# A change to a kernel

A Trainium2 kernel in Tile for eight cores. Each change is traced through the code before it is run; then its result is given, and at the end why.

## The inputs

From the reference program:

~~~python
kernel_name = 'mk_adaln_ffn_d2_seqx_r8_296993'
~~~

The reference program's inputs, by name, type and shape, before any split over the cores:

~~~text
x: bfloat16 [32, 32, 512]
cond_128: bfloat16 [32, 128]
fside_S_0: bfloat16 [32]
L0_cond_weight: bfloat16 [32, 8, 9]
L0_cond_c_weight: bfloat16 [32, 128]
L0_ffn_w_gate: bfloat16 [8, 170, 64]
L0_ffn_w_up: bfloat16 [8, 170, 64]
L0_ffn_w_down: bfloat16 [8, 64, 170]
L1_cond_W0: bfloat16 [128, 128]
L1_cond_b0: bfloat16 [128]
L1_cond_W1: bfloat16 [128, 128]
L1_cond_b1: bfloat16 [128]
L1_cond_W2: bfloat16 [128, 8]
L1_cond_b2: bfloat16 [8]
L1_cond_weight: bfloat16 [8, 32, 32, 1]
L1_cond_bias_k: bfloat16 [8, 32]
L1_ffn_gate_w: bfloat16 [32, 512]
L1_ffn_expert_w: bfloat16 [32, 512, 512]
L1_ffn_expert_b: bfloat16 [32, 512]
~~~

## The kernel

This version passes the check below. Lines that stand in the diff are not repeated here, as marked.

~~~python
import numpy as np
import ml_dtypes
from concourse import bass, mybir
F32 = mybir.dt.float32
BF = mybir.dt.bfloat16
U32 = mybir.dt.uint32
AF = mybir.ActivationFunctionType
ALU = mybir.AluOpType
AX = mybir.AxisListType
GROUPS = [list(range(8))]
CAP = 32
# ... lines 12 to 20 stand in the diff
    tr = [(1, 2, 3), (1, 4, 5), (1, 7, 6), (2, 4, 6), (2, 5, 7), (3, 4, 7), (3, 6, 5)]
    s = np.zeros((8, 8), np.float32)
    s[0, :] = 1.0
    for i in range(1, 8):
        s[i, i] = 1.0
        s[i, 0] = -1.0
    for a, b, c in tr:
        for p, q, r in ((a, b, c), (b, c, a), (c, a, b)):
            s[q, r] = 1.0
            s[p, r] = -1.0
    return s
S = _signs()
def _variants():
    out = []
    for a in range(4):
        pats, idx = [], []
        for k in range(8):
            p = (S[2 * a, k], S[2 * a + 1, k])
            if p not in pats:
                pats.append(p)
            idx.append(pats.index(p))
# ... lines 42 to 465 stand in the diff
~~~

## The check

Each version is built for the chip and then run in the instruction-level simulator with its race detector on. The run must end, and the outputs must be finite and agree with the reference within bounds. A version can fail by a data race, a semaphore race, a deadlock, NaN or inf, wrong values, a read of memory that it has not written, or a refusal by the build. The simulator fills memory that was never written with NaN and refuses most reads of bytes that still belong to an earlier tile. Tile gives a tile its slot at its first write; tiles of one tag take their slots in the order in which the code first writes them, while other ready work may be reordered; a deadlock over slots is found when the kernel is built. The race detector takes semaphore waits and drains, with what follows from them, as order. Queue order serves between TensorE's matmuls and transposes, except in the row-tile case below; on another engine it does not order a compute instruction's write after an earlier compute instruction's read, whatever the distance. It also counts as data races, when nothing orders them, two engines on one PSUM bank and 32-partition quadrant, reads included; two matmuls from different row tiles of one tiling mode into one bank and quadrant; and two Pool instructions in which different Q7 cores both read or both write the same 16 partitions, the cores being counted from each operand's start partition. A wait on an engine's compute instruction covers its earlier compute instructions. Most reads of SBUF or PSUM bytes last written under another tensor's name are refused, padding included.

## Change 1, to the kernel above

~~~diff
--- before.py
+++ after.py
@@ -12,9 +12,13 @@
 NW = 8 * 170 * 64
 def input_shard_spec():
     ax = ("core_a", "core_b", "hbm")
+    pair = ("core_a", "core_b")
     return {
         "x": (ax, None, None),
         "cond_128": (ax, None),
+        "L0_ffn_w_gate": (pair, "hbm", None),
+        "L0_ffn_w_up": (pair, "hbm", None),
+        "L0_ffn_w_down": (pair, None, "hbm"),
         "L1_ffn_expert_w": (ax, None, None),
     }
 def _signs():
@@ -42,424 +46,528 @@
         out.append((pats, idx))
     return out
 VAR = _variants()
+_COLS = {}
 def _consts():
     p = np.arange(128)
-    ident = np.eye(128)
-    m8 = (p[:, None] // 8 == p[None, :] // 8).astype(np.float32)
-    m32 = (p[:, None] // 32 == np.arange(4)[None, :]).astype(np.float32)
-    tri = (p[:, None] <= p[None, :]).astype(np.float32)
     sg = np.zeros((128, 16))
     for a in range(4):
         for v, (s0, s1) in enumerate(VAR[a][0]):
             sg[:64, a * 4 + v] = s0
             sg[64:, a * 4 + v] = s1
-    io = np.broadcast_to(np.arange(1, 33)[None, :], (128, 32))
-    ones = np.ones((128, 128))
-    return np.concatenate([ident, m8, m32, tri, sg, io, ones], 1).astype(ml_dtypes.bfloat16)
+    parts = {
+        "m8": p[:, None] // 8 == p[None, :] // 8,
+        "rep8": (p[:, None] == p[None, :] % 8),
+        "ident": np.eye(128),
+        "ones": np.ones((128, 128)),
+        "m32": p[:, None] // 32 == np.arange(4)[None, :],
+        "sgn": sg,
+        "pm": np.broadcast_to(np.array([1.0, -1.0, 1.0, -1.0])[None, :], (128, 4)),
+        "io0": np.broadcast_to(np.arange(0, 32)[None, :], (128, 32)),
+        "io1": np.broadcast_to(np.arange(1, 33)[None, :], (128, 32)),
+        "tri": p[:, None] <= p[None, :],
+    }
+    at, cols = 0, []
+    for name, v in parts.items():
+        v = np.asarray(v, np.float32)
+        _COLS[name] = (at, at + v.shape[1])
+        at += v.shape[1]
+        cols.append(v)
+    return np.concatenate(cols, 1).astype(ml_dtypes.bfloat16)
+def _down_blocks(i, kap):
+    j0 = i & 1
+    want = [(j0, S[i, 2 * kap]), (1 - j0, S[i, 2 * kap + 1])]
+    have = [(0, 1), (1, 1), (0, -1), (1, -1), (0, 1), (1, 1), (0, -1)]
+    for f in range(7):
+        for l in range(f + 1, 7):
+            if have[f] == want[0] and have[l] == want[1]:
+                return f, l + 1, l - f
+    raise AssertionError
 def kernel(tc, ins, outs):
     nc = tc.nc
     out = outs[0]
     V, A, G, T, SY = nc.vector, nc.scalar, nc.gpsimd, nc.tensor, nc.sync
+    ET = mybir.EngineType
     cn = _consts()
     NCN = cn.shape[1]
     table = nc.inline_tensor(cn, name="consts")
     with tc.sbuf_pool(name="sb", bufs=1) as sb, tc.psum_pool(name="ps", bufs=8) as ps:
         def pt(shape=(128, 512), dt=F32):
             return ps.tile(list(shape), dt, name="pt", tag="pt")
-        C = sb.tile([128, NCN], BF, name="C")
-        ident = C[:, 0:128]
-        m8 = C[:, 128:256]
-        m32 = C[:, 256:260]
-        tri = C[:, 260:388]
-        sgn = C[:, 388:404]
-        iot = C[:, 404:436]
-        ones = C[:, 436:564]
-        onesf = sb.tile([128, 128], F32, name="onesf")
-        V.memset(onesf[:], 1.0)
-        xp = sb.tile([128, 520], BF, name="xp")
-        V.memset(xp[:, 0:4], 0.0)
-        V.memset(xp[:, 516:520], 0.0)
-        cw0 = sb.tile([32, 72], BF, name="cw0")
-        wg = sb.tile([85, 8, 2, 64], BF, name="wg")
-        wu = sb.tile([85, 8, 2, 64], BF, name="wu")
-        wd = sb.tile([128, 4, 170], BF, name="wd")
+        def ptb():
+            return pt((128, 1024), BF)
+        def st(shape, dt=BF, name=None):
+            return sb.tile(list(shape), dt, name=name)
+        C = st([128, NCN], name="C")
+        K = {n: C[:, a:b] for n, (a, b) in _COLS.items()}
+        ident, ones, iot0, iot1 = K["ident"], K["ones"], K["io0"], K["io1"]
+        wgu = st([85, 2, 2, 64], name="wgu")
+        wd = st([128, 85], name="wd")
+        xp = st([128, 520], name="xp")
+        wcv = st([8, 32, 9], name="wcv")
+        SY.dma_start(out=wgu[:, 0], in_=ins["L0_ffn_w_gate"].rearrange("j o d -> o j d"))
+        A.dma_start(out=wgu[:, 1], in_=ins["L0_ffn_w_up"].rearrange("j o d -> o j d"))
+        SY.dma_start(out=wd[:], in_=ins["L0_ffn_w_down"].rearrange("j d h -> (j d) h"))
+        A.dma_start(out=wcv[:], in_=ins["L0_cond_weight"].rearrange("o c t -> c o t"))
         SY.dma_start(out=C[:], in_=table[:, :])
-        SY.dma_start(out=cw0[:], in_=ins["L0_cond_weight"].rearrange("o c t -> o (c t)"))
-        SY.dma_start(out=xp[:, 4:516], in_=ins["x"].rearrange("n c l -> (n c) l"))
-        A.dma_start(out=wg[:], in_=ins["L0_ffn_w_gate"].rearrange("j (p q) d -> p j q d", q=2))
-        A.dma_start(out=wu[:], in_=ins["L0_ffn_w_up"].rearrange("j (p q) d -> p j q d", q=2))
-        A.dma_start(out=wd[:], in_=ins["L0_ffn_w_down"].rearrange("j d h -> (j d) h").rearrange("(c p) h -> p c h", p=128))
-        cd = sb.tile([4, 128], BF, name="cd")
-        ccw = sb.tile([32, 128], BF, name="ccw")
-        fs = sb.tile([1, 32], BF, name="fs")
-        W0 = sb.tile([128, 128], BF, name="W0")
-        W1 = sb.tile([128, 128], BF, name="W1")
-        W2 = sb.tile([128, 8], BF, name="W2")
-        b0 = sb.tile([128, 1], BF, name="b0")
-        b1 = sb.tile([128, 1], BF, name="b1")
-        b2 = sb.tile([1, 8], BF, name="b2")
-        wc = sb.tile([8, 32, 4, 32], BF, name="wc")
-        bk = sb.tile([8, 32], BF, name="bk")
-        gw = sb.tile([32, 512], BF, name="gw")
-        eb = sb.tile([32, 512], BF, name="eb")
+        A.dma_start(out=xp[:, 4:516], in_=ins["x"].rearrange("n c l -> (n c) l"))
+        cd = st([4, 128], name="cd")
+        ccw = st([32, 128], name="ccw")
+        fs = st([1, 32], name="fs")
+        W0 = st([128, 128], name="W0")
+        W1 = st([128, 128], name="W1")
+        W2 = st([128, 8], name="W2")
+        b0 = st([128, 1], name="b0")
+        b1 = st([128, 1], name="b1")
+        b2 = st([1, 8], name="b2")
+        wc = st([8, 32, 4, 32], name="wc")
+        bk = st([8, 32], name="bk")
+        gw = st([32, 512], name="gw")
+        eb = st([32, 512], name="eb")
         SY.dma_start(out=cd[:], in_=ins["cond_128"][:, :])
         SY.dma_start(out=ccw[:], in_=ins["L0_cond_c_weight"][:, :])
-        SY.dma_start(out=fs[:], in_=ins["fside_S_0"][:].unsqueeze(0))
         SY.dma_start(out=W0[:], in_=ins["L1_cond_W0"][:, :])
         SY.dma_start(out=b0[:], in_=ins["L1_cond_b0"][:].unsqueeze(1))
+        SY.dma_start(out=fs[:], in_=ins["fside_S_0"][:].unsqueeze(0))
         SY.dma_start(out=W1[:], in_=ins["L1_cond_W1"][:, :])
         SY.dma_start(out=b1[:], in_=ins["L1_cond_b1"][:].unsqueeze(1))
         SY.dma_start(out=W2[:], in_=ins["L1_cond_W2"][:, :])
         SY.dma_start(out=b2[:], in_=ins["L1_cond_b2"][:].unsqueeze(0))
+        SY.dma_start(out=bk[:], in_=ins["L1_cond_bias_k"][:, :])
         for n in range(4):
-            G.dma_start(out=wc[:, :, n, :], in_=ins["L1_cond_weight"].rearrange("k o i u -> k o (i u)"))
-        SY.dma_start(out=bk[:], in_=ins["L1_cond_bias_k"][:, :])
+            SY.dma_start(out=wc[:, :, n, :], in_=ins["L1_cond_weight"].rearrange("k o i u -> k o (i u)"))
         SY.dma_start(out=gw[:], in_=ins["L1_ffn_gate_w"][:, :])
+        ew = [st([128, 4, 512], name=f"ew{e}") for e in range(4)]
+        for e in range(4):
+            for hf in range(2):
+                SY.dma_start(
+                    out=ew[e][:, hf * 2 : hf * 2 + 2, :],
+                    in_=ins["L1_ffn_expert_w"][e, hf * 256 : (hf + 1) * 256, :].rearrange("(c p) d -> p c d", p=128),
+                )
         SY.dma_start(out=eb[:], in_=ins["L1_ffn_expert_b"][:, :])
-        ew = [sb.tile([128, 4, 512], BF, name=f"ew{e}") for e in range(4)]
-        for e in range(4):
-            SY.dma_start(out=ew[e][:], in_=ins["L1_ffn_expert_w"][e].rearrange("(c p) d -> p c d", p=128))
-        wt = sb.tile([128, 9, 128], BF, name="wt")
-        cw3 = cw0[:].rearrange("o (c t) -> o t c", t=9)
-        wrep = sb.tile([32, 9, 16, 8], BF, name="wrep")
-        V.tensor_copy(wrep[:, 0:5], cw3[:, 0:5].unsqueeze(2).to_broadcast([32, 5, 16, 8]))
-        G.tensor_copy(wrep[:, 5:9], cw3[:, 5:9].unsqueeze(2).to_broadcast([32, 4, 16, 8]))
-        for t0 in range(0, 9, 4):
-            n = min(4, 9 - t0)
-            p = pt()
-            for t in range(n):
-                T.matmul(
-                    p[:, t * 128 : (t + 1) * 128],
-                    lhsT=wrep[:, t0 + t].rearrange("o r c -> o (r c)"),
-                    rhs=ident[0:32, 0:32].unsqueeze(1).to_broadcast([32, 4, 32]),
-                    start=True,
-                    stop=True,
-                )
-            V.tensor_tensor(
-                wt[:, t0 : t0 + n, :],
-                p[:, 0 : n * 128].rearrange("p (t f) -> p t f", t=n),
-                m8.unsqueeze(1).to_broadcast([128, n, 128]),
-                ALU.mult,
-            )
-        p = pt((128, 1024), BF)
-        T.transpose(p[:, 0:4], cd[:], ident[0:4, 0:4])
-        T.transpose(p[:, 4:36], ccw[:], ident[0:32, 0:32])
-        cT = sb.tile([128, 36], BF, name="cT")
-        V.tensor_copy(cT[:], p[:, 0:36])
-        cr = sb.tile([128, 4, 32], BF, name="cr")
+        with tc.manual_schedule(engines={ET.PE, ET.Activation, ET.DVE}):
+            _body(tc, nc, ins, out, locals())
+def _body(tc, nc, ins, out, env):
+    V, A, G, T, SY = nc.vector, nc.scalar, nc.gpsimd, nc.tensor, nc.sync
+    sb, st, pt, ptb, K = env["sb"], env["st"], env["pt"], env["ptb"], env["K"]
+    ident, ones, iot0, iot1 = K["ident"], K["ones"], K["io0"], K["io1"]
+    wgu, wd, xp, wcv = env["wgu"], env["wd"], env["xp"], env["wcv"]
+    cd, ccw, fs, W0, W1, W2 = (env[n] for n in ("cd", "ccw", "fs", "W0", "W1", "W2"))
+    b0, b1, b2, wc, bk, gw, eb, ew = (env[n] for n in ("b0", "b1", "b2", "wc", "bk", "gw", "eb", "ew"))
+    onesf = st([128, 128], F32, name="onesf")
+    acc = st([128, 3], F32, name="acc")
+    V.memset(acc[:], 0.0)
+    V.memset(onesf[:], 1.0 / NW)
+    V.memset(xp[:, 0:4], 0.0)
+    V.memset(xp[:, 516:520], 0.0)
+    warm = st([128, 512], name="warm")
+    V.memset(warm[:], 0.0)
+    p = pt()
+    for _ in range(5):
+        T.matmul(p[:], lhsT=warm[:, 0:128], rhs=warm[:], start=True, stop=True)
+    V.tensor_reduce(acc[0:85, 0:2], wgu[:].rearrange("p m j d -> p m (j d)"), axis=AX.X, op=ALU.add, apply_absolute_value=True)
+    V.tensor_reduce(acc[:, 2:3], wd[:], axis=AX.X, op=ALU.add, apply_absolute_value=True)
+    accs = st([128, 8, 3], F32, name="accs")
+    with tc.collective(replica_groups=GROUPS, shared_outs=[accs[:]], sems=1) as cc:
+        inc = cc.remote_dma_broadcast_einops(accs[:], acc[:], remote_sem=cc.sems[0], repeat="R p f -> S p R f")
+        cc.wait_inc(cc.sems[0], inc, acquire=[accs[:]])
+    wt = st([128, 9, 128], name="wt")
+    wv = wcv[:].rearrange("c o t -> c t o")
+    def conv_w(t0, n):
+        p = pt()
+        T.matmul(
+            p[:, 0 : n * 128],
+            lhsT=K["rep8"][0:8, :],
+            rhs=wv[:, t0 : t0 + n, :].unsqueeze(2).to_broadcast([8, n, 4, 32]),
+            start=True,
+            stop=True,
+        )
         V.tensor_tensor(
-            cr[:],
-            cT[:, 0:4].unsqueeze(2).to_broadcast([128, 4, 32]),
-            cT[:, 4:36].unsqueeze(1).to_broadcast([128, 4, 32]),
+            wt[:, t0 : t0 + n, :],
+            p[:, 0 : n * 128].rearrange("p (t f) -> p t f", t=n),
+            K["m8"].unsqueeze(1).to_broadcast([128, n, 128]),
             ALU.mult,
         )
-        fsr = sb.tile([1, 128], BF, name="fsr")
-        V.tensor_copy(fsr[:].rearrange("p (n c) -> p n c", n=4), fs[:].unsqueeze(1).to_broadcast([1, 4, 32]))
-        tot = {}
-        def absmean(name, raw, rows):
-            acc = sb.tile([128, 1], F32, name="acc" + name)
-            V.memset(acc[:], 0.0)
-            V.tensor_reduce(acc[0:rows, :], raw, axis=AX.X, op=ALU.add, apply_absolute_value=True)
-            p = pt()
-            T.matmul(p[:, 0:1], lhsT=onesf[:], rhs=acc[:], start=True, stop=True)
-            sc = sb.tile([128, 3], F32, name="sc" + name)
-            V.tensor_scalar(sc[:, 0:1], p[:, 0:1], 1.0 / NW, None, ALU.mult)
-            V.tensor_scalar(sc[:, 1:2], p[:, 0:1], 0.5 / NW, None, ALU.mult)
-            V.tensor_scalar(sc[:, 2:3], p[:, 0:1], -0.5 / NW, None, ALU.mult)
-            tot[name] = sc
-        tern = {}
-        for name, raw in (("g", wg), ("u", wu)):
-            absmean(name, raw[:].rearrange("p j q d -> p (j q d)"), 85)
-            sc = tot[name]
-            hi = sb.tile([85, 8, 2, 64], BF, name="hi" + name)
-            lo = sb.tile([85, 8, 2, 64], BF, name="lo" + name)
-            V.tensor_scalar(hi[:], raw[:], sc[0:85, 1:2], None, ALU.is_gt)
-            V.tensor_scalar(lo[:], raw[:], sc[0:85, 2:3], None, ALU.is_lt)
-            tt = sb.tile([85, 2, 4, 3, 64], BF, name="t" + name)
-            h5 = hi[:].rearrange("p (b j) q d -> p b j q d", j=2)
-            l5 = lo[:].rearrange("p (b j) q d -> p b j q d", j=2)
-            for q in range(2):
-                V.tensor_tensor(tt[:, q, :, 0:2, :], h5[:, :, :, q, :], l5[:, :, :, q, :], ALU.subtract)
-                V.tensor_copy(tt[:, q, :, 2, :], tt[:, q, :, 0, :])
-            tern[name] = tt
-        absmean("d", wd[:].rearrange("p c h -> p (c h)"), 128)
-        sc = tot["d"]
-        hid = sb.tile([128, 4, 170], BF, name="hid")
-        lod = sb.tile([128, 4, 170], BF, name="lod")
-        td = sb.tile([128, 4, 170], BF, name="td")
-        V.tensor_scalar(hid[:], wd[:], sc[:, 1:2], None, ALU.is_gt)
-        V.tensor_scalar(lod[:], wd[:], sc[:, 2:3], None, ALU.is_lt)
-        V.tensor_tensor(td[:], hid[:], lod[:], ALU.subtract)
-        fin = sb.tile([128, 1], F32, name="fin")
-        V.tensor_tensor(fin[:], tot["u"][:, 0:1], tot["d"][:, 0:1], ALU.mult)
-        U = sb.tile([128, 8, 4, 85], BF, name="U")
-        for m0 in range(0, 8, 2):
-            p = pt((128, 1024), BF)
-            pv = p[:, 0 : 8 * 86].rearrange("p (g c) -> p g c", c=86)
-            for mm in range(2):
-                for mi, mat in enumerate("gu"):
-                    for q in range(2):
-                        src = tern[mat][:, q, (m0 + mm) // 2, mm : mm + 2, :]
-                        T.transpose(pv[:, mm * 4 + mi * 2 + q, 0:85], src.rearrange("p j d -> p (j d)"), ident[0:85, 0:85])
-            A.copy(U[:, m0 : m0 + 2, :, :].rearrange("p m g c -> p (m g) c"), pv[:, :, 0:85])
-        tdT = sb.tile([85, 2, 2, 512], BF, name="tdT")
-        for q in range(2):
-            p = pt((128, 1024), BF)
-            for c in range(4):
-                T.transpose(
-                    p[0:85, c * 128 : (c + 1) * 128],
-                    td[:, c, :].rearrange("p (h q) -> p q h", q=2)[:, q, :],
-                    ident,
-                )
-            V.tensor_copy(tdT[:, 0, q, :], p[0:85, 0:512])
-            V.tensor_scalar(tdT[:, 1, q, :], p[0:85, 0:512], -1.0, None, ALU.mult)
-        xs = sb.tile([128, 4, 4, 128], BF, name="xs")
-        for a in range(4):
-            p = pt()
-            for t in range(9):
-                T.matmul(p[:, 0:128], lhsT=xp[:, a * 128 + t : a * 128 + t + 128], rhs=wt[:, t, :], start=(t == 0), stop=False)
-            T.matmul(p[:, 0:128], lhsT=ones, rhs=cr[:].rearrange("p n c -> p (n c)"), start=False, stop=False)
-            T.matmul(p[:, 0:128], lhsT=ones[0:1, :], rhs=fsr[:], start=False, stop=True)
-            nv = len(VAR[a][0])
+    conv_w(0, 4)
+    p = ptb()
+    T.transpose(p[:, 0:4], cd[:], ident[0:4, 0:4])
+    T.transpose(p[:, 4:36], ccw[:], ident[0:32, 0:32])
+    cT = st([128, 36], name="cT")
+    V.tensor_copy(cT[:], p[:, 0:36])
+    b01 = st([128, 2], F32, name="b01")
+    p = pt()
+    T.matmul(p[:, 0:24], lhsT=onesf[:], rhs=accs[:].rearrange("p r f -> p (r f)"), start=True, stop=True)
+    sc = st([128, 3], F32, name="sc")
+    V.tensor_reduce(sc[:], p[:, 0:24].rearrange("p (r f) -> p f r", f=3), axis=AX.X, op=ALU.add)
+    hi = st([85, 2, 128], name="hi")
+    lo = st([85, 2, 128], name="lo")
+    tt = st([85, 2, 3, 64], name="tt")
+    for m in range(2):
+        raw = wgu[:, m].rearrange("p j d -> p (j d)")
+        V.tensor_scalar(hi[:, m], raw, 2.0, sc[0:85, m : m + 1], ALU.mult, ALU.is_gt)
+        V.tensor_scalar(lo[:, m], raw, -2.0, sc[0:85, m : m + 1], ALU.mult, ALU.is_gt)
+    V.tensor_tensor(tt[:, :, 0:2, :].rearrange("p m j d -> p m (j d)"), hi[:], lo[:], ALU.subtract)
+    V.tensor_tensor(tt[:, :, 2, :], hi[:, :, 0:64], lo[:, :, 0:64], ALU.subtract)
+    p = ptb()
+    pv = p[:, 0 : 4 * 86].rearrange("p (g c) -> p g c", c=86)
+    for par in range(2):
+        for m in range(2):
+            T.transpose(pv[:, par * 2 + m, 0:85], tt[:, m, par : par + 2, :].rearrange("p j d -> p (j d)"), ident[0:85, 0:85])
+    us = st([128, 340], name="us")
+    V.tensor_copy(us[:].rearrange("p (g c) -> p g c", g=4), pv[:, :, 0:85])
+    hd = st([128, 85], name="hd")
+    ld = st([128, 85], name="ld")
+    td = st([128, 85], name="td")
+    V.tensor_scalar(hd[:], wd[:], 2.0, sc[:, 2:3], ALU.mult, ALU.is_gt)
+    V.tensor_scalar(ld[:], wd[:], -2.0, sc[:, 2:3], ALU.mult, ALU.is_gt)
+    V.tensor_tensor(td[:], hd[:], ld[:], ALU.subtract)
+    p = ptb()
+    T.transpose(p[0:85, 0:128], td[:], ident)
+    ds = st([85, 512], name="ds")
+    V.tensor_tensor(
+        ds[:].rearrange("p (v f) -> p v f", v=4),
+        p[0:85, 0:128].unsqueeze(1).to_broadcast([85, 4, 128]),
+        K["pm"][0:85, :].unsqueeze(2).to_broadcast([85, 4, 128]),
+        ALU.mult,
+    )
+    U = st([128, 8, 340], name="U")
+    D = st([85, 8, 448], name="D")
+    with tc.collective(replica_groups=GROUPS, shared_outs=[U[:], D[:]], sems=2) as cc:
+        inc = cc.remote_dma_broadcast_einops(U[:], us[:], remote_sem=cc.sems[0], repeat="R p f -> S p R f")
+        inc2 = cc.remote_dma_broadcast_einops(D[:], ds[:, 0:448], remote_sem=cc.sems[1], repeat="R p f -> S p R f")
+        cc.wait_inc(cc.sems[0], inc, acquire=[U[:]])
+        cc.wait_inc(cc.sems[1], inc2, acquire=[D[:]])
+    fin = st([128, 1], F32, name="fin")
+    V.tensor_tensor(fin[:], sc[:, 1:2], sc[:, 2:3], ALU.mult)
+    conv_w(4, 4)
+    conv_w(8, 1)
+    V.tensor_copy(b01[:, 0:1], b0[:])
+    V.tensor_copy(b01[:, 1:2], b1[:])
+    cr = st([128, 4, 32], name="cr")
+    V.tensor_tensor(
+        cr[:],
+        cT[:, 0:4].unsqueeze(2).to_broadcast([128, 4, 32]),
+        cT[:, 4:36].unsqueeze(1).to_broadcast([128, 4, 32]),
+        ALU.mult,
+    )
+    fsr = st([1, 128], name="fsr")
+    V.tensor_copy(fsr[:].rearrange("p (n c) -> p n c", n=4), fs[:].unsqueeze(1).to_broadcast([1, 4, 32]))
+    xs = st([128, 4, 4, 128], name="xs")
+    crf = cr[:].rearrange("p n c -> p (n c)")
+    def conv(a, on_act):
+        p = pt()
+        for t in range(9):
+            T.matmul(p[:, 0:128], lhsT=xp[:, a * 128 + t : a * 128 + t + 128], rhs=wt[:, t, :], start=(t == 0), stop=False)
+        T.matmul(p[:, 0:128], lhsT=ones, rhs=crf, start=False, stop=False)
+        T.matmul(p[:, 0:128], lhsT=ones[0:1, :], rhs=fsr[:], start=False, stop=True)
+        nv = len(VAR[a][0])
+        if on_act:
+            for v in range(nv):
+                A.activation(xs[:, a, v, :], p[:, 0:128], AF.Copy, scale=sgf[:, a * 4 + v : a * 4 + v + 1])
+        else:
             V.tensor_tensor(
                 xs[:, a, 0:nv, :],
                 p[:, 0:128].unsqueeze(1).to_broadcast([128, nv, 128]),
-                sgn[:, a * 4 : a * 4 + nv].unsqueeze(2).to_broadcast([128, nv, 128]),
+                K["sgn"][:, a * 4 : a * 4 + nv].unsqueeze(2).to_broadcast([128, nv, 128]),
                 ALU.mult,
             )
-        b01 = sb.tile([128, 2], F32, name="b01")
-        V.tensor_copy(b01[:, 0:1], b0[:])
-        V.tensor_copy(b01[:, 1:2], b1[:])
+    sgf = st([128, 16], F32, name="sgf")
+    V.tensor_copy(sgf[:], K["sgn"])
+    p = pt()
+    T.matmul(p[:, 0:4], lhsT=W0[:], rhs=cT[:, 0:4], start=True, stop=True)
+    h1 = st([128, 4], name="h1")
+    A.activation(h1[:], p[:, 0:4], AF.Gelu, bias=b01[:, 0:1])
+    conv(0, False)
+    p = pt()
+    T.matmul(p[:, 0:4], lhsT=W1[:], rhs=h1[:], start=True, stop=True)
+    h2 = st([128, 4], name="h2")
+    A.activation(h2[:], p[:, 0:4], AF.Gelu, bias=b01[:, 1:2])
+    conv(1, False)
+    p = pt()
+    T.matmul(p[0:4, 0:8], lhsT=h2[:], rhs=W2[:], start=True, stop=False)
+    T.matmul(p[0:4, 0:8], lhsT=ones[0:1, 0:4], rhs=b2[:], start=False, stop=True)
+    sm = st([4, 8], F32, name="sm")
+    sv = st([4, 4], F32, name="sv")
+    V.tensor_reduce(sv[:, 0:1], p[0:4, 0:8], axis=AX.X, op=ALU.max, negate=True)
+    A.activation(sm[:], p[0:4, 0:8], AF.Exp, bias=sv[:, 0:1], accum_out=sv[:, 1:2])
+    dum = st([128, 1], F32, name="dum")
+    conv(2, False)
+    V.reciprocal(sv[:, 2:3], sv[:, 1:2])
+    att = st([4, 8], name="att")
+    V.tensor_scalar(att[:], sm[:], sv[:, 2:3], None, ALU.mult)
+    A.activation(dum[:], onesf[:, 0:1], AF.Silu)
+    conv(3, True)
+    h = st([128, 8, 2, 85], name="h")
+    hT = st([85, 8, 2, 128], name="hT")
+    U5 = U[:].rearrange("p (b h) (q f) -> p b h q f", h=2, q=2)
+    def gate_up(k):
         p = pt()
-        T.matmul(p[:, 0:4], lhsT=W0[:], rhs=cT[:, 0:4], start=True, stop=True)
-        h1 = sb.tile([128, 4], BF, name="h1")
-        A.activation(h1[:], p[:, 0:4], AF.Gelu, bias=b01[:, 0:1])
-        p = pt()
-        T.matmul(p[:, 0:4], lhsT=W1[:], rhs=h1[:], start=True, stop=True)
-        h2 = sb.tile([128, 4], BF, name="h2")
-        A.activation(h2[:], p[:, 0:4], AF.Gelu, bias=b01[:, 1:2])
-        p = pt()
-        T.matmul(p[0:4, 0:8], lhsT=h2[:], rhs=W2[:], start=True, stop=False)
-        T.matmul(p[0:4, 0:8], lhsT=ones[0:1, 0:4], rhs=b2[:], start=False, stop=True)
-        sm = sb.tile([4, 8], F32, name="sm")
-        st = sb.tile([4, 4], F32, name="st")
-        V.tensor_reduce(st[:, 0:1], p[0:4, 0:8], axis=AX.X, op=ALU.max, negate=True)
-        A.activation(sm[:], p[0:4, 0:8], AF.Exp, bias=st[:, 0:1], accum_out=st[:, 1:2])
-        V.reciprocal(st[:, 2:3], st[:, 1:2])
-        att = sb.tile([4, 8], BF, name="att")
-        V.tensor_scalar(att[:], sm[:], st[:, 2:3], None, ALU.mult)
-        p = pt((128, 1024), BF)
-        T.transpose(p[0:8, 0:4], att[:], ident[0:4, 0:4])
-        attT = sb.tile([8, 4], BF, name="attT")
-        V.tensor_copy(attT[:], p[0:8, 0:4])
-        R = sb.tile([8, 4, 32], BF, name="R")
+        for a in range(4):
+            m = (2 * a) ^ k
+            T.matmul(
+                p[:, 0:340],
+                lhsT=xs[:, a, VAR[a][1][k], :],
+                rhs=U5[:, m // 2, :, m % 2, :],
+                start=(a == 0),
+                stop=(a == 3),
+            )
+        p4 = p[:, 0:340].rearrange("p (h m o) -> p h m o", h=2, m=2)
+        sl = sb.tile([128, 2, 85], F32, name="sl", tag="sl", bufs=3)
+        A.activation(sl[:], p4[:, :, 0, :], AF.Silu, scale=sc[:, 0:1])
+        V.tensor_tensor(h[:, k], p4[:, :, 1, :], sl[:], ALU.mult)
+    def h_t(k):
+        p = ptb()
+        for q in range(2):
+            T.transpose(p[0:85, q * 128 : (q + 1) * 128], h[:, k, q, :], ident)
+        dst = hT[:, k, :, :].rearrange("p q f -> p (q f)")
+        if k % 2 == 0:
+            A.copy(dst, p[0:85, 0:256])
+        else:
+            V.tensor_copy(dst, p[0:85, 0:256])
+    gate_up(0)
+    gate_up(1)
+    p = ptb()
+    T.transpose(p[0:8, 0:4], att[:], ident[0:4, 0:4])
+    attT = st([8, 4], name="attT")
+    V.tensor_copy(attT[:], p[0:8, 0:4])
+    R = st([8, 4, 32], name="R")
+    V.tensor_tensor(
+        R[:],
+        attT[:].unsqueeze(2).to_broadcast([8, 4, 32]),
+        bk[:].unsqueeze(1).to_broadcast([8, 4, 32]),
+        ALU.mult,
+    )
+    Rm = R[:].rearrange("p n o -> p (n o)")
+    gate_up(2)
+    h_t(0)
+    gate_up(3)
+    h_t(1)
+    pB = pt()
+    for o in range(32):
+        T.matmul(
+            pB[:, o * 4 : o * 4 + 4],
+            lhsT=wc[:, o, :, :].rearrange("k n i -> k (n i)"),
+            rhs=attT[:],
+            start=True,
+            stop=True,
+        )
+    T.matmul(pB[:, 128:129], lhsT=Rm, rhs=ones[0:8, 0:1], start=True, stop=True)
+    B = st([128, 4, 32], name="B")
+    V.tensor_tensor(
+        B[:],
+        pB[:, 0:128].rearrange("p (o n) -> p n o", n=4),
+        K["m32"].unsqueeze(2).to_broadcast([128, 4, 32]),
+        ALU.mult,
+    )
+    Bm = B[:].rearrange("p n o -> p (n o)")
+    ab = st([128, 1], F32, name="ab")
+    V.tensor_copy(ab[:], pB[:, 128:129])
+    gate_up(4)
+    h_t(2)
+    gate_up(5)
+    h_t(3)
+    gT = st([128, 4, 32], name="gT")
+    p = ptb()
+    for c in range(4):
+        T.transpose(p[:, c * 32 : c * 32 + 32], gw[:, c * 128 : (c + 1) * 128], ident[0:32, 0:32])
+    V.tensor_copy(gT[:].rearrange("p c e -> p (c e)"), p[:, 0:128])
+    gate_up(6)
+    h_t(4)
+    gate_up(7)
+    h_t(5)
+    acc2 = pt()
+    D4 = D[:].rearrange("p (b h) (v f) -> p b h v f", h=2, v=7)
+    def down(i):
+        for q in range(2):
+            for kap in range(4):
+                f, l, stp = _down_blocks(i, kap)
+                T.matmul(
+                    acc2[:, kap * 128 : (kap + 1) * 128],
+                    lhsT=hT[:, i, q, :],
+                    rhs=D4[:, (i >> 1) ^ kap, q, f:l:stp, :],
+                    start=(i == 0 and q == 0 and kap == 0),
+                    stop=(i == 7 and q == 1),
+                    skip_group_check=True,
+                )
+    down(0)
+    down(1)
+    h_t(6)
+    down(2)
+    down(3)
+    h_t(7)
+    for i in range(4, 8):
+        down(i)
+    x1 = st([128, 512], F32, name="x1")
+    x1b = st([128, 512], name="x1b")
+    pm = pt()
+    T.matmul(pm[:], lhsT=ones[0:8, :], rhs=Rm.unsqueeze(1).to_broadcast([8, 4, 128]), start=True, stop=False)
+    for hf in range(2):
+        sl_ = slice(hf * 256, hf * 256 + 256)
+        V.scalar_tensor_tensor(x1b[:, sl_], acc2[:, sl_], fin[:, 0:1], xp[:, 4 + hf * 256 : 260 + hf * 256], ALU.mult, ALU.add)
+    WT = [st([128, 4, 512], name=f"WT{e}") for e in range(4)]
+    def expert_t(e, c2, eng):
+        p = ptb()
+        for c in range(2):
+            for oc in range(4):
+                T.transpose(
+                    p[:, c * 512 + oc * 128 : c * 512 + oc * 128 + 128],
+                    ew[e][:, oc, (c2 * 2 + c) * 128 : (c2 * 2 + c + 1) * 128],
+                    ident,
+                )
+        dst = WT[e][:, c2 * 2 : c2 * 2 + 2, :].rearrange("p c f -> p (c f)")
+        if eng is V:
+            V.tensor_copy(dst, p[:])
+        else:
+            A.copy(dst, p[:])
+    x2T = st([128, 4, 128], name="x2T")
+    for c in range(4):
+        T.matmul(pm[:, c * 128 : (c + 1) * 128], lhsT=x1b[:, c * 128 : (c + 1) * 128], rhs=Bm, start=False, stop=True, skip_group_check=True)
+    x2 = st([128, 512], name="x2")
+    p2 = pt()
+    T.matmul(p2[:], lhsT=Bm, rhs=x1b[:], start=True, stop=True)
+    A.copy(x2T[:, 0:2].rearrange("p c f -> p (c f)"), pm[:, 0:256])
+    V.tensor_copy(x2T[:, 2:4].rearrange("p c f -> p (c f)"), pm[:, 256:512])
+    pl = pt()
+    for c in range(4):
+        T.matmul(pl[:, 0:32], lhsT=x2T[:, c, :], rhs=env_gT(gT, c), start=(c == 0), stop=(c == 3))
+    A.activation(x2[:], p2[:], AF.Identity, bias=ab[:, 0:1])
+    expert_t(0, 0, A)
+    mx = st([128, 8], F32, name="mx")
+    mi = st([128, 8], U32, name="mi")
+    V.max(mx[:], pl[:, 0:32])
+    V.max_index(mi[:], mx[:], pl[:, 0:32])
+    oe = st([128, 2, 32], name="oe")
+    V.tensor_tensor(
+        oe[:],
+        iot0.unsqueeze(1).to_broadcast([128, 2, 32]),
+        mi[:, 0:2].unsqueeze(2).to_broadcast([128, 2, 32]),
+        ALU.is_equal,
+    )
+    pp = pt()
+    T.matmul(pp[:, 0:32], lhsT=K["tri"], rhs=oe[:, 0, :], start=True, stop=False)
+    T.matmul(pp[:, 0:32], lhsT=K["tri"], rhs=oe[:, 1, :], start=False, stop=True)
+    expert_t(0, 1, A)
+    msk = st([128, 32], name="msk")
+    V.tensor_tensor(msk[:], oe[:, 0, :], oe[:, 1, :], ALU.add)
+    pos = st([128, 32], name="pos")
+    V.tensor_tensor(pos[:], pp[:, 0:32], msk[:], ALU.mult)
+    P = st([128, 32, CAP], name="P")
+    for hf in range(2):
         V.tensor_tensor(
-            R[:],
-            attT[:].unsqueeze(2).to_broadcast([8, 4, 32]),
-            bk[:].unsqueeze(1).to_broadcast([8, 4, 32]),
-            ALU.mult,
-        )
-        p = pt()
-        for o in range(32):
-            T.matmul(
-                p[:, o * 4 : o * 4 + 4],
-                lhsT=wc[:, o, :, :].rearrange("k n i -> k (n i)"),
-                rhs=attT[:],
-                start=True,
-                stop=True,
-            )
-        B = sb.tile([128, 4, 32], BF, name="B")
-        V.tensor_tensor(
-            B[:],
-            p[:, 0:128].rearrange("p (o n) -> p n o", n=4),
-            m32.unsqueeze(2).to_broadcast([128, 4, 32]),
-            ALU.mult,
-        )
-        Bm = B[:].rearrange("p n o -> p (n o)")
-        Rm = R[:].rearrange("p n o -> p (n o)")
-        p = pt()
-        T.matmul(p[:, 0:1], lhsT=Rm, rhs=ones[0:8, 0:1], start=True, stop=True)
-        ab = sb.tile([128, 1], F32, name="ab")
-        V.tensor_copy(ab[:], p[:, 0:1])
-        gT = sb.tile([128, 4, 32], BF, name="gT")
-        p = pt((128, 1024), BF)
-        for c in range(4):
-            T.transpose(p[:, c * 32 : c * 32 + 32], gw[:, c * 128 : (c + 1) * 128], ident[0:32, 0:32])
-        V.tensor_copy(gT[:].rearrange("p c e -> p (c e)"), p[:, 0:128])
-        h = sb.tile([128, 8, 2, 85], BF, name="h")
-        hT = sb.tile([85, 8, 2, 128], BF, name="hT")
-        for k in range(8):
-            p = pt()
-            for a in range(4):
-                T.matmul(
-                    p[:, 0:340],
-                    lhsT=xs[:, a, VAR[a][1][k], :],
-                    rhs=U[:, (2 * a) ^ k, :, :].rearrange("p g c -> p (g c)"),
-                    start=(a == 0),
-                    stop=(a == 3),
-                )
-            sl = sb.tile([128, 170], F32, name="sl", tag="sl", bufs=3)
-            A.activation(sl[:], p[:, 0:170], AF.Silu, scale=tot["g"][:, 0:1])
-            V.tensor_tensor(h[:, k, :, :].rearrange("p q c -> p (q c)"), p[:, 170:340], sl[:], ALU.mult)
-            p2 = pt((128, 1024), BF)
-            for q in range(2):
-                T.transpose(p2[0:85, q * 128 : (q + 1) * 128], h[:, k, q, :], ident)
-            A.copy(hT[:, k, :, :].rearrange("p q f -> p (q f)"), p2[0:85, 0:256])
-        acc = pt()
-        first = True
-        for i in range(8):
-            for q in range(2):
-                for k in range(8):
-                    neg = 0 if S[i, k] > 0 else 1
-                    j = i ^ k
-                    T.matmul(
-                        acc[:, k * 64 : (k + 1) * 64],
-                        lhsT=hT[:, i, q, :],
-                        rhs=tdT[:, neg, q, j * 64 : (j + 1) * 64],
-                        start=first,
-                        stop=(i == 7 and q == 1),
-                        skip_group_check=True,
-                    )
-                    first = False
-        x1 = sb.tile([128, 512], F32, name="x1")
-        x1b = sb.tile([128, 512], BF, name="x1b")
-        V.scalar_tensor_tensor(x1b[:], acc[:], fin[:, 0:1], xp[:, 4:516], ALU.mult, ALU.add)
-        V.scalar_tensor_tensor(x1[:], acc[:], fin[:, 0:1], xp[:, 4:516], ALU.mult, ALU.add)
-        x2T = sb.tile([128, 4, 128], BF, name="x2T")
-        p = pt()
-        for c in range(4):
-            T.matmul(p[:, c * 128 : (c + 1) * 128], lhsT=x1b[:, c * 128 : (c + 1) * 128], rhs=Bm, start=True, stop=False)
-            T.matmul(p[:, c * 128 : (c + 1) * 128], lhsT=ones[0:8, :], rhs=Rm, start=False, stop=True)
-        A.copy(x2T[:].rearrange("p c f -> p (c f)"), p[:])
-        x2 = sb.tile([128, 512], BF, name="x2")
-        p = pt()
-        T.matmul(p[:], lhsT=Bm, rhs=x1b[:], start=True, stop=True)
-        V.tensor_scalar(x2[:], p[:], ab[:, 0:1], None, ALU.add)
-        p = pt()
-        for c in range(4):
-            T.matmul(p[:, 0:32], lhsT=x2T[:, c, :], rhs=gT[:, c, :], start=(c == 0), stop=(c == 3))
-        lg = sb.tile([128, 32], F32, name="lg")
-        V.tensor_copy(lg[:], p[:, 0:32])
-        mx = sb.tile([128, 8], F32, name="mx")
-        mi = sb.tile([128, 8], U32, name="mi")
-        V.max(mx[:], lg[:])
-        V.max_index(mi[:], mx[:], lg[:])
-        idf = sb.tile([128, 2], F32, name="idf")
-        V.tensor_scalar(idf[:], mi[:, 0:2], 1.0, None, ALU.add)
-        oe1 = sb.tile([128, 32], BF, name="oe1")
-        oe2 = sb.tile([128, 32], BF, name="oe2")
-        msk = sb.tile([128, 32], BF, name="msk")
-        V.tensor_scalar(oe1[:], iot, idf[:, 0:1], None, ALU.is_equal)
-        V.tensor_scalar(oe2[:], iot, idf[:, 1:2], None, ALU.is_equal)
-        V.tensor_tensor(msk[:], oe1[:], oe2[:], ALU.add)
-        df = sb.tile([128, 4], F32, name="df")
-        V.tensor_tensor(df[:, 0:1], mx[:, 0:1], mx[:, 1:2], ALU.subtract)
-        A.activation(df[:, 1:2], df[:, 0:1], AF.Tanh, scale=0.5)
-        V.tensor_scalar(df[:, 2:3], df[:, 1:2], 0.5, 0.5, ALU.mult, ALU.add)
-        V.tensor_scalar(df[:, 3:4], df[:, 1:2], -0.5, 0.5, ALU.mult, ALU.add)
-        p = pt()
-        T.matmul(p[:, 0:32], lhsT=tri, rhs=msk[:], start=True, stop=True)
-        pos = sb.tile([128, 32], BF, name="pos")
-        V.tensor_tensor(pos[:], p[:, 0:32], msk[:], ALU.mult)
-        P = sb.tile([128, 32, CAP], BF, name="P")
-        V.tensor_tensor(
-            P[:],
-            iot.unsqueeze(1).to_broadcast([128, 32, CAP]),
-            pos[:].unsqueeze(2).to_broadcast([128, 32, CAP]),
+            P[:, hf * 16 : hf * 16 + 16],
+            iot1.unsqueeze(1).to_broadcast([128, 16, CAP]),
+            pos[:, hf * 16 : hf * 16 + 16].unsqueeze(2).to_broadcast([128, 16, CAP]),
             ALU.is_equal,
         )
-        Pf = P[:].rearrange("p e s -> p (e s)")
-        sbuf_send = sb.tile([128, 8, 4, 128], BF, name="sbuf_send")
-        XG = sb.tile([128, 8, 512], BF, name="XG")
-        for hf in range(2):
-            for c in range(4):
-                p = pt()
-                T.matmul(p[:], lhsT=x2[:, c * 128 : (c + 1) * 128], rhs=Pf[:, hf * 512 : (hf + 1) * 512], start=True, stop=True)
-                dst = sbuf_send[:, hf * 4 : hf * 4 + 4, c, :]
-                src = p[:].rearrange("p (s f) -> p s f", s=4)
-                if c % 2 == 0:
-                    A.copy(dst, src)
-                else:
-                    V.tensor_copy(dst, src)
-        with tc.collective(replica_groups=GROUPS, shared_outs=[XG[:]], sems=1) as cc:
-            (r0,) = cc.sems
-            inc = cc.remote_dma_broadcast_einops(
-                XG[:], sbuf_send[:].rearrange("p s c f -> p s (c f)"), remote_sem=r0, rearrange="R P S F -> S P R F"
+    Pf = P[:].rearrange("p e s -> p (e s)")
+    df = st([128, 4], F32, name="df")
+    V.tensor_tensor(df[:, 0:1], mx[:, 0:1], mx[:, 1:2], ALU.subtract)
+    XS = [st([128, 8, 2, 128], name=f"XS{i}") for i in range(2)]
+    XG = [st([128, 8, 256], name=f"XG{i}") for i in range(2)]
+    def gather(c, hf, eng):
+        p = pt()
+        T.matmul(p[:], lhsT=x2[:, c * 128 : (c + 1) * 128], rhs=Pf[:, hf * 512 : (hf + 1) * 512], start=True, stop=True)
+        dst = XS[c // 2][:, hf * 4 : hf * 4 + 4, c % 2, :]
+        src = p[:].rearrange("p (s f) -> p s f", s=4)
+        if eng is V:
+            V.tensor_copy(dst, src)
+        else:
+            A.copy(dst, src)
+    gather(0, 0, A)
+    gather(1, 0, A)
+    gather(0, 1, V)
+    gather(1, 1, A)
+    gather(2, 0, V)
+    gather(3, 0, A)
+    gather(2, 1, V)
+    gather(3, 1, A)
+    with tc.collective(replica_groups=GROUPS, shared_outs=[XG[0][:], XG[1][:]], sems=2) as cc:
+        incs = [
+            cc.remote_dma_broadcast_einops(
+                XG[i][:], XS[i][:].rearrange("p s c f -> p s (c f)"), remote_sem=cc.sems[i], rearrange="R P S F -> S P R F"
             )
-            cc.wait_inc(r0, inc, acquire=[XG[:]])
-        cwt = sb.tile([128, 32], BF, name="cwt")
-        tw = sb.tile([128, 32], BF, name="tw")
-        V.tensor_scalar(tw[:], oe1[:], df[:, 2:3], None, ALU.mult)
-        V.scalar_tensor_tensor(cwt[:], oe2[:], df[:, 3:4], tw[:], ALU.mult, ALU.add)
-        Pw = sb.tile([128, 32, CAP], BF, name="Pw")
-        V.tensor_tensor(Pw[:], P[:], cwt[:].unsqueeze(2).to_broadcast([128, 32, CAP]), ALU.mult)
-        Pwf = Pw[:].rearrange("p e s -> p (e s)")
-        PT = sb.tile([128, 8, 128], BF, name="PT")
-        p = pt((128, 1024), BF)
+            for i in range(2)
+        ]
+        for i in range(2):
+            cc.wait_inc(cc.sems[i], incs[i], acquire=[XG[i][:]])
+    A.activation(df[:, 1:2], df[:, 0:1], AF.Tanh, scale=0.5)
+    expert_t(1, 0, A)
+    expert_t(1, 1, V)
+    V.tensor_scalar(df[:, 2:3], df[:, 1:2], 0.5, 0.5, ALU.mult, ALU.add)
+    V.tensor_scalar(df[:, 3:4], df[:, 1:2], -0.5, 0.5, ALU.mult, ALU.add)
+    cwt = st([128, 32], name="cwt")
+    tw = st([128, 32], name="tw")
+    V.tensor_scalar(tw[:], oe[:, 0, :], df[:, 2:3], None, ALU.mult)
+    V.scalar_tensor_tensor(cwt[:], oe[:, 1, :], df[:, 3:4], tw[:], ALU.mult, ALU.add)
+    expert_t(2, 0, A)
+    expert_t(2, 1, V)
+    expert_t(3, 0, A)
+    expert_t(3, 1, V)
+    XR = st([128, 4, 8, 8, 16], name="XR")
+    pf = []
+    def relay(c):
+        x4 = XG[c // 2][:].rearrange("p r (b s) -> p b r s", s=16)
+        V.tensor_copy(XR[:, c], x4[:, (c % 2) * 8 : (c % 2) * 8 + 8])
+    def ffn(c, g):
+        T.matmul(
+            pf[g][:],
+            lhsT=XR[:, c, g].rearrange("p r s -> p (r s)"),
+            rhs=WT[g // 2][:, c, :],
+            start=(c == 0),
+            stop=(c == 3),
+        )
+    Ys = [st([128, 4, 512], name=f"Ys{i}") for i in range(2)]
+    YR = [st([64, 8, 512], name=f"YR{i}") for i in range(2)]
+    for c in range(2):
+        relay(c)
+        for g in range(8):
+            if c == 0:
+                pf.append(pt())
+            ffn(c, g)
+    relay(2)
+    relay(3)
+    for g in range(8):
+        ffn(2, g)
+        ffn(3, g)
+        if g % 2 == 0:
+            A.copy(Ys[g // 4][:, g % 4, :], pf[g][:])
+        else:
+            V.tensor_copy(Ys[g // 4][:, g % 4, :], pf[g][:])
+    with tc.collective(replica_groups=GROUPS, shared_outs=[YR[0][:], YR[1][:]], sems=2) as cc:
+        incs = [
+            cc.remote_dma_broadcast_einops(
+                YR[i][:], Ys[i][:], remote_sem=cc.sems[i], rearrange="R (S s) g f -> S (g s) R f"
+            )
+            for i in range(2)
+        ]
+        for i in range(2):
+            cc.wait_inc(cc.sems[i], incs[i], acquire=[YR[i][:]])
+    Pw = st([128, 32, CAP], name="Pw")
+    V.tensor_tensor(Pw[:], P[:], cwt[:].unsqueeze(2).to_broadcast([128, 32, CAP]), ALU.mult)
+    Pwf = Pw[:].rearrange("p e s -> p (e s)")
+    PT = [st([64, 8, 128], name=f"PT{i}") for i in range(2)]
+    for i in range(2):
+        p = ptb()
         for c in range(8):
-            T.transpose(p[:, c * 128 : (c + 1) * 128], Pwf[:, c * 128 : (c + 1) * 128], ident)
-        A.copy(PT[:].rearrange("p c f -> p (c f)"), p[:])
-        cwT = sb.tile([32, 128], BF, name="cwT")
-        p = pt((128, 1024), BF)
-        T.transpose(p[0:32, 0:128], cwt[:], ident)
-        V.tensor_copy(cwT[:], p[0:32, 0:128])
-        WT = [sb.tile([128, 4, 512], BF, name=f"WT{e}") for e in range(4)]
-        for e in range(4):
-            for c2 in range(2):
-                p = pt((128, 1024), BF)
-                for c in range(2):
-                    for oc in range(4):
-                        T.transpose(
-                            p[:, c * 512 + oc * 128 : c * 512 + oc * 128 + 128],
-                            ew[e][:, oc, (c2 * 2 + c) * 128 : (c2 * 2 + c + 1) * 128],
-                            ident,
-                        )
-                dst = WT[e][:, c2 * 2 : c2 * 2 + 2, :].rearrange("p c f -> p (c f)")
-                if c2 == 0:
-                    V.tensor_copy(dst, p[:])
-                else:
-                    A.copy(dst, p[:])
-        XR = sb.tile([128, 32, 8, 16], BF, name="XR")
-        XG4 = XG[:].rearrange("p r (b s) -> p b r s", s=16)
-        for c in range(4):
-            eng = V if c % 2 == 0 else G
-            eng.tensor_copy(XR[:, c * 8 : (c + 1) * 8], XG4[:, c * 8 : (c + 1) * 8])
-        Ys = [sb.tile([128, 4, 512], BF, name=f"Ys{i}") for i in range(2)]
-        YR = sb.tile([128, 8, 512], BF, name="YR")
-        for g in range(8):
-            e = g // 2
-            p = pt()
-            for c in range(4):
-                T.matmul(
-                    p[:],
-                    lhsT=XR[:, c * 8 + g].rearrange("p r s -> p (r s)"),
-                    rhs=WT[e][:, c, :],
-                    start=(c == 0),
-                    stop=(c == 3),
-                )
-            if g % 2 == 0:
-                A.copy(Ys[g // 4][:, g % 4, :], p[:])
-            else:
-                V.tensor_copy(Ys[g // 4][:, g % 4, :], p[:])
-        with tc.collective(replica_groups=GROUPS, shared_outs=[YR[:]], sems=1) as cc:
-            (r0,) = cc.sems
-            inc = 0
-            for i in range(2):
-                inc += cc.remote_dma_broadcast_einops(
-                    YR[i * 64 : (i + 1) * 64, :, :], Ys[i][:], remote_sem=r0, rearrange="R (S s) g f -> S (g s) R f"
-                )
-            cc.wait_inc(r0, inc, acquire=[YR[:]])
-        p = pt()
+            o = c * 128 + i * 64
+            T.transpose(p[0:64, c * 128 : (c + 1) * 128], Pwf[:, o : o + 64], ident)
+        A.copy(PT[i][:].rearrange("p c f -> p (c f)"), p[0:64, :])
+    cwT = st([32, 128], name="cwT")
+    p = ptb()
+    T.transpose(p[0:32, 0:128], cwt[:], ident)
+    V.tensor_copy(cwT[:], p[0:32, 0:128])
+    V.scalar_tensor_tensor(x1[:], acc2[:], fin[:, 0:1], xp[:, 4:516], ALU.mult, ALU.add)
+    p = pt()
+    T.matmul(p[:], lhsT=cwT[:], rhs=eb[:], start=True, stop=False)
+    for i in range(2):
         for c in range(8):
-            T.matmul(p[:], lhsT=PT[:, c, :], rhs=YR[:, c, :], start=(c == 0), stop=False)
-        T.matmul(p[:], lhsT=cwT[:], rhs=eb[:], start=False, stop=True)
-        res = sb.tile([128, 512], BF, name="res")
-        V.tensor_tensor(res[:], p[:], x1[:], ALU.add)
-        every = sb.tile([128, 8, 512], BF, name="every")
-        with tc.collective(replica_groups=GROUPS, shared_outs=[every[:]], sems=1) as cc:
-            (r0,) = cc.sems
-            inc = cc.remote_dma_broadcast_einops(every[:], res[:], remote_sem=r0, repeat="R p f -> S p R f")
-            cc.wait_inc(r0, inc, acquire=[every[:]])
-        SY.dma_start(
-            out=out.rearrange("(r n) c l -> (n c) r l", r=8), in_=every[:]
-        )
+            T.matmul(p[:], lhsT=PT[i][:, c, :], rhs=YR[i][:, c, :], start=False, stop=(i == 1 and c == 7))
+    res = st([128, 512], name="res")
+    V.tensor_tensor(res[:], p[:], x1[:], ALU.add)
+    every = st([128, 8, 512], name="every")
+    with tc.collective(replica_groups=GROUPS, shared_outs=[every[:]], sems=1) as cc:
+        (r0,) = cc.sems
+        inc = cc.remote_dma_broadcast_einops(every[:], res[:], remote_sem=r0, repeat="R p f -> S p R f")
+        cc.wait_inc(r0, inc, acquire=[every[:]])
+    SY.dma_start(out=out.rearrange("(r n) c l -> (n c) r l", r=8), in_=every[:])
+def env_gT(gT, c):
+    return gT[:, c, :]
~~~

### Trace

1. The hunks in order.
 - `input_shard_spec` splits three FFN weights over `pair` and `hbm`.
 - `_consts` names its columns. `_down_blocks` is new.
 - `kernel` reloads everything as `wgu`, `wd`, `wcv` and so on, then calls `_body` under `tc.manual_schedule(engines={ET.PE, ET.Activation, ET.DVE})`.
 - In `_body`: a sums broadcast into `accs`; ternary shards broadcast into `U` and `D` (two semaphores); `conv`, `gate_up`, `h_t`, `down`.
 - Then routing with `XS`/`XG` (two semaphores), `relay`/`ffn` with the list `pf`, `YR` in two halves (two semaphores), `PT` in two halves, a late `x1`, and the last broadcast.
 - All PSUM tiles still have tag `pt`, `bufs=8`.

2. Shards. Is the per-core weight slice the shape the tiles want? Eight cores over three axes make `pair` 4 and `hbm` 2. Gate is 8 × 170 × 64, so a core holds 2 × 85 × 64, and `wgu[:, 0]` is [85, 2, 64]. Down gives 2 × 64 × 85, so `wd` is [128, 85]. The shapes match, and `NW = 8 * 170 * 64` still counts the whole matrix, because `accs` gathers all eight sums.

3. Scale. `acc` is cleared by `V.memset(acc[:], 0.0)` before rows 0 to 84 of columns 0 and 1 are reduced, so the unwritten rows 85 to 127 are zero. `onesf` holds 1/NW, so the matmul gives 24 columns and the reduce over r gives three means. The test `2*w > mean` equals `w > mean/2`, and `-2*w > mean` equals the low test. This closes.

4. `U`. `pv` group par*2+m, 85 columns each, is 340 columns in `us`. Rank r = 2*pair + hbm, so `U5[:, m // 2, :, m % 2, :]` takes both `hbm` halves of block pair m//2, starting from j = m%2. For k=0, a=0, m=0 the rhs is [128, 2, 170], 340 columns in one bank. For k=7, a=3, m = 6^7 = 1: pair 0, parity 1, which `tt` lays as j1, j0. The wait on `cc.sems[0]` acquires `U`, which closes the first read.

5. `_down_blocks`: can the search fail? Blocks 0 to 6 are (0,+), (1,+), (0,-), (1,-), (0,+), (1,+), (0,-). The eight wanted ordered pairs are found at (0,1), (0,3), (2,5), (2,3), (1,4), (1,2), (3,4), (3,6). The slice `f:l:stp` with l = last+1 and step last−f names exactly two blocks. 448 columns are seven blocks of 64, so all indices are in range.

6. `acc2` accumulation. Only i=0, q=0, kap=0 has `start`. The Trainium skill's PSUM page says that the first clears the bits of the whole bank, and that later matmuls overwrite where a bit is clear and add where it is set. Regions kap=1..3 therefore overwrite first and add later. `pm` starts with a 512-column matmul and the four that follow add. Values hold.

7. New operands. `V.max_index` reads `pl` from PSUM with `mx` in SBUF: one PSUM tensor input. `x1b` reads `acc2` from PSUM and `xp` from SBUF. GpSimd no longer does any copy. `sgf` is written before `conv(3, True)` reads it, and every `attT` transpose has `att` written earlier.

8. PSUM slots. PSUM has 8 banks of 2 KiB per partition and `pt` has `bufs=8`, so eight live tiles fill it. `acc2 = pt()` is first written by `down(0)`. Its readers are `V.scalar_tensor_tensor(x1b[:, sl_], acc2[:, sl_], ...)` and, far below, `V.scalar_tensor_tensor(x1[:], acc2[:], fin[:, 0:1], xp[:, 4:516], ALU.mult, ALU.add)`, placed after `V.tensor_copy(cwT[:], p[0:32, 0:128])`. In the former code both reads stood together right after the accumulation. So `acc2` keeps its slot until that late line.

9. Which tiles are live when `pf` fills? `pm`, `p2`, `pl`, `pp`, the gather tiles and the expert transpose tiles all have their last readers above `relay(0)`, so those seven slots can be free. The loop `for c in range(2)` at c=0 runs `pf.append(pt())` and `ffn(0, g)` for g=0..7:
 - g=0: live `acc2`, `pf[0]`: 2 slots.
 - g=3: 5 slots.
 - g=6: `acc2` and `pf[0..6]`: 8 slots, pool full.
 - g=7: the first write of `pf[7]` needs a ninth slot.

10. Can any of `pf[0..6]` be released first? `pf[g]` is read only by the `Ys` copies in the last g loop, after `ffn(2, g)` and `ffn(3, g)`. Those matmuls stand on TensorE behind `ffn(0, 7)`, and accumulation for `pf[0]` ends only with `stop=(c == 3)`. So no `pf` tile leaves before `pf[7]` gets a slot.

11. Can `acc2` be released first? That needs the `x1` line on VectorE. Under `manual_schedule` with DVE named, the name and the engine list indicate that VectorE follows the written order. Ahead of `x1` on VectorE stand the odd `Ys` copies, such as `V.tensor_copy(Ys[g // 4][:, g % 4, :], pf[g][:])` for g=1, which need `ffn(3, 1)`; and the `cwT` copy, whose PSUM tile `p` is of the same tag and is written after `pf[7]` in tag order. So `x1` waits for the copies, the copies wait for TensorE, TensorE waits at `ffn(0, 7)`, and that waits for `x1`. The cycle is closed.

12. Could a reordering break it? The operands of `x1` (`acc2`, `fin`, `xp`) are ready early, so a scheduler free to pull it forward could release `acc2`. The change takes that freedom away for DVE. No other line frees a slot.

13. Remaining places. `YR[i]` at 64 partitions matches `PT[i]`, cut at `o = c * 128 + i * 64`. `XG` halves have one semaphore each with its own wait. `XR` columns are written by `relay` before the `ffn` calls that read them. None of these comes before the slot cycle.

14. Forecast. The one fault found is nine live tiles in an eight-slot tag, with the ninth slot's release ordered behind the work that needs it. It does not depend on timing and would be found when the kernel is built, as a deadlock over slots. The doubt left is whether VectorE's order could let `x1` go early.

Verdict before the run: it deadlocks (chance of passing: 7 in 100).

### Result

The version deadlocked.

~~~text
concourse.bass_interp.DeadlockException: Deadlock detected!
Tile pt_715 (needed by I-716, InstMatmult from kernel.py::511) is waiting for a slot of tag 'pt' (without tag= or offset=, a tile's tag is its name) of pool 'ps' (bufs=8); all of that tag's slots are held by pt_457, pt_701, pt_703, pt_705, pt_707, pt_709, pt_711, pt_713.
If the tiles on a line above must be live at the same time, raise bufs= for their tag or give some of them another tag.
Core 0, ins I-718, InstMatmult from kernel.py::511 deadlocked waiting for instruction I-716, InstMatmult from kernel.py::511 to start in instruction I-718
Core 0, ins I-719, InstMatmult from kernel.py::511 deadlocked waiting for instruction I-718, InstMatmult from kernel.py::511 to start in instruction I-719
Core 0, ins I-728, InstMatmult from kernel.py::511 deadlocked waiting for instruction I-718, InstMatmult from kernels/tile_own_7
~~~

## Trying a fix

Steps 9 to 11 found this: pt_715 is `pf[7]`, pt_457 is `acc2`, and pt_701 to pt_713 are `pf[0]` to `pf[6]`. The repair places the last read of `acc2` ahead of `ffn(0, 7)`'s needs on VectorE; before `XR` suffices.

~~~diff
--- before.py
+++ after.py
@@ -503,4 +503,5 @@
     expert_t(3, 0, A)
     expert_t(3, 1, V)
+    V.scalar_tensor_tensor(x1[:], acc2[:], fin[:, 0:1], xp[:, 4:516], ALU.mult, ALU.add)
     XR = st([128, 4, 8, 8, 16], name="XR")
     pf = []
@@ -556,5 +557,4 @@
     T.transpose(p[0:32, 0:128], cwt[:], ident)
     V.tensor_copy(cwT[:], p[0:32, 0:128])
-    V.scalar_tensor_tensor(x1[:], acc2[:], fin[:, 0:1], xp[:, 4:516], ALU.mult, ALU.add)
     p = pt()
     T.matmul(p[:], lhsT=cwT[:], rhs=eb[:], start=True, stop=False)
~~~

The `x1` line then waits only for finished sums and earlier VectorE work, so `acc2` leaves and the eight `pf` tiles fill exactly eight slots. The `PT` tiles follow and take slots that the `Ys` copies free. `x1` has its own SBUF tile, so space and values stay the same. The remaining risk is a race or numerical fault that the deadlock hid. Chance of passing: 85 in 100.

The patched version stopped with an error in the simulator.

~~~text
concourse.bass_interp.WorkerFailure: Worker process crashed during simulation: 1 (exit code 1), 2 (exit code 1), 3 (exit code 1), 4 (exit code 1), 5 (exit code 1), 6 (exit code 1), 7 (exit code 1), 8 (exit code 1)
Worker 1 raised RuntimeError: Attempt to read from psum tensor pt_532 but that data is in the middle of an accumulation group.
(The other workers' errors are in this exception's `raised`, and on stderr.)
~~~

### A second try, on top of the first

The slot fault of the first try is gone, and a fault that it hid shows. Counting one number per tile and instruction from `acc2`, pt_457: 64 `down` matmuls and two `h_t` of four reach 529, `x1` and `x1b` take 530 and 531, so pt_532 is `pm`. The change opens one unclosed group over 512 columns with `start=True, stop=False`, then adds four 128-column matmuls with `stop=True, skip_group_check=True`. No stop matches the opened group, likely because skipped matmuls do not close a checked group, so a copy into `x2T` reads an open one. `acc2` skips on all its matmuls and was read. The repair supplies groups whose start and stop cover the same columns, checked. The bias joins each column block as a pair, since early narrow starts would clear one another's bits. The other printed groups match.

~~~diff
--- before.py
+++ after.py
@@ -400,5 +400,4 @@
     x1b = st([128, 512], name="x1b")
     pm = pt()
-    T.matmul(pm[:], lhsT=ones[0:8, :], rhs=Rm.unsqueeze(1).to_broadcast([8, 4, 128]), start=True, stop=False)
     for hf in range(2):
         sl_ = slice(hf * 256, hf * 256 + 256)
@@ -421,5 +420,6 @@
     x2T = st([128, 4, 128], name="x2T")
     for c in range(4):
-        T.matmul(pm[:, c * 128 : (c + 1) * 128], lhsT=x1b[:, c * 128 : (c + 1) * 128], rhs=Bm, start=False, stop=True, skip_group_check=True)
+        T.matmul(pm[:, c * 128 : (c + 1) * 128], lhsT=x1b[:, c * 128 : (c + 1) * 128], rhs=Bm, start=True, stop=False)
+        T.matmul(pm[:, c * 128 : (c + 1) * 128], lhsT=ones[0:8, :], rhs=Rm, start=False, stop=True)
     x2 = st([128, 512], name="x2")
     p2 = pt()
~~~

Each block now opens and closes on its own 128 columns before the next start, in the form that the passing kernel used. A later start clears bits only, not finished sums, and both copies stand after all eight matmuls. The sums and the count of PSUM tiles stay the same. The remaining risk is a race or wrong value further down that the stop in the simulator hid. Chance of passing: 80 in 100.

The patched version passed the check.

The runs confirm that the early `x1` line clears the deadlock and that checked pairs on equal columns clear the open group; not how skipped matmuls are tracked. The first patch removes the slot deadlock itself. The second only quiets the check, for the sums in `pm` hold in either form. The patched version was not run on a chip. Given up is the one wide bias matmul ahead of `x1b`: eight matmuls now replace five. "The other printed groups match" is false: `acc2` blocks kap=1..3 have a stop but no start of their own.

## Why change 1 failed

The rule comes from `bufs=8` and the written order that `manual_schedule` keeps: a tile's slot is free only after its last reader, so no reader may stand behind work that needs that slot. The earlier kernel read `acc` into `x1` directly after `x1b`, and it finished and copied each g's PSUM tile before the lines that write the next.

The second point is inferred from the simulator's refusal and the run that passed: a checked start over 512 columns was not closed by four matmuls with `skip_group_check=True` on 128 columns each. The second patch changed both the skipping and the columns, so the runs do not tell which of the two left the group open. For these sums the earlier kernel had the form of the patch, with a start and a stop on each block of 128 columns and no skipped check. The Trainium skill's page "PSUM — Partial Sum Buffer" says that the last-matmul flag has no observable effect on hardware, so the missing stop is a matter for the check, and the sums that step 6 derives for `pm` still hold.

On a chip. The build stops while the instructions are being ordered, so no program exists and nothing reaches a chip.

The trace in hindsight. The forecast was right. Steps 8 to 11 decided it: the late reader of `acc2`, the slot count to the full pool at `pf[6]`, and the cycle through VectorE, TensorE and `x1`.

Step 13 ends with a false sentence, "None of these comes before the slot cycle": the `XG` collective and `relay(0)` are written before `ffn(0, 7)`. They hold no PSUM slot, so the forecast does not change.

Step 11 rested on the inferred meaning of `manual_schedule`; the result settles that `x1` was not pulled forward.

Step 6 followed the values of `pm` but not whether its group closes for the check. The deadlock hid that fault, and the patched version mends both.

To carry over. When a change holds one PSUM accumulator per group across a loop, count those tiles together with every older tile of the tag whose last reader is written later, and compare the total with `bufs`, above all where the engine order is fixed. Also look, before the first read, at how each group that is opened under the group check is closed; a checked start and stop on the same columns is a form that passed here.
